# A change to a kernel

A Trainium2 kernel in raw Bass. Each change is traced through the code before it is run; then its result is given, and at the end why.

## The inputs

From the reference program:

~~~python
kernel_name = 'mk_xattn_seq_d2_seqx_r4_15ef7e'
~~~

The reference program's inputs, by name, type and shape:

~~~text
x: float32 [2, 512, 512]
ctx_2048: float32 [2, 1024, 512]
mask_Bx1xSxS2_ff0: float32 [2, 1, 512, 1024]
L0_xattn_Wq: float32 [512, 512]
L0_xattn_bq: float32 [512]
L0_xattn_Wk: float32 [512, 128]
L0_xattn_bk: float32 [128]
L0_xattn_Wv: float32 [512, 128]
L0_xattn_bv: float32 [128]
L0_xattn_Wo: float32 [512, 512]
L0_xattn_bo: float32 [512]
L0_xattn_gamma: float32 [512]
L0_xattn_beta: float32 [512]
L1_xattn_ln1_scale: float32 [512]
L1_xattn_ln1_offset: float32 [512]
L1_xattn_wq1: float32 [512, 2048]
L1_xattn_bq1: float32 [2048]
L1_xattn_wk1: float32 [512, 2048]
L1_xattn_bk1: float32 [2048]
L1_xattn_wv1: float32 [512, 2048]
L1_xattn_bv1: float32 [2048]
L1_xattn_wo1: float32 [2048, 512]
L1_xattn_bo1: float32 [512]
L1_xattn_bias_k1: float32 [1, 1, 16, 128]
L1_xattn_bias_v1: float32 [1, 1, 16, 128]
L1_xattn_ln2_scale: float32 [512]
L1_xattn_ln2_offset: float32 [512]
L1_xattn_wq2: float32 [512, 2048]
L1_xattn_bq2: float32 [2048]
L1_xattn_wk2: float32 [512, 2048]
L1_xattn_bk2: float32 [2048]
L1_xattn_wv2: float32 [512, 2048]
L1_xattn_bv2: float32 [2048]
L1_xattn_wo2: float32 [2048, 512]
L1_xattn_bo2: float32 [512]
L1_xattn_bias_k2: float32 [1, 1, 16, 128]
L1_xattn_bias_v2: float32 [1, 1, 16, 128]
L1_xattn_ln_mlp_scale: float32 [512]
L1_xattn_ln_mlp_offset: float32 [512]
L1_xattn_w_fc1: float32 [512, 2048]
L1_xattn_b_fc1: float32 [2048]
L1_xattn_w_fc2: float32 [2048, 512]
L1_xattn_b_fc2: float32 [512]
~~~

## The kernel

This version passes the check below. Parts that the changes do not touch are left out, as marked.

~~~python
from contextlib import ExitStack
import numpy as np
import concourse.bass as bass
from concourse import mybir
F32 = mybir.dt.float32
F32R = mybir.dt.float32r
BF16 = mybir.dt.bfloat16
F16 = mybir.dt.float16
ALU = mybir.AluOpType
ACT = mybir.ActivationFunctionType
AX = mybir.AxisListType
P = 128
B, L, S, D = 2, 512, 1024, 512
# ... lines 14 to 62 left out
def build(nc, d):
    with ExitStack() as ctx:
# ... lines 65 to 88 left out
        ident = sb("ident", [P, P], F32)
# ... lines 90 to 140 left out
        wo = sb("wo", [P, 2, D], F32R, 2)
        proj = sb("proj", [P, 512], F32, 2)
        cT = [nc.alloc_sbuf_tensor_at(f"cT{i}", [P, L], F32R, offset=at[0] - (2 - i) * 2048) for i in range(2)]
        projected_at = at[0]
        kT = [sb(f"kT{h}_", [P, S], F32R, 2) for h in range(2)]
        qT = [sb(f"qT{h}_", [P, L], F32R, 2) for h in range(2)]
# ... lines 147 to 165 left out
        gT = [[sb(f"gT{k}{i}_", [P, L], F32R, 2) for i in range(2)] for k in range(2)]
# ... lines 167 to 169 left out
        w2 = (wo_even, wo)
        assert max(ends) <= nc.sbuf_usable_end, (max(ends), nc.sbuf_usable_end)
        ps_s = [ctx.enter_context(nc.psum_tensor(f"ps_s{i}", [P, S], F32)) for i in range(2)]
        ps_t = [ctx.enter_context(nc.psum_tensor(f"ps_t{i}", [P, 512], F32)) for i in range(2)]
        ps_m = [ctx.enter_context(nc.psum_tensor(f"ps_m{i}", [P, 512], F32)) for i in range(2)]
        ring1 = [*ps_t, *ps_m]
# ... lines 176 to 193 left out
        m_filled, m_free = sem("m_filled"), sem("m_free")
# ... lines 195 to 212 left out
        px_done, c_hi = sem("px_done"), sem("c_hi")
# ... lines 214 to 237 left out
        turn_banks = [*ps_t, ps_m[1]]
# ... lines 239 to 252 left out
        def turned_bank(c):
            return ps_s[c // 2][:, c % 2 * 512:(c % 2 + 1) * 512]
        @block.sync
        def _(sp):
# ... lines 257 to 261 left out
            def load_wob(b, f):
# ... lines 263 to 265 left out
                sp.dma_start(wob[f % 2][:], d["wo"][f, :, :, :]).then_inc(wob_in[f % 2], 16)
# ... lines 267 to 286 left out
            def batch(b, last):
# ... lines 288 to 322 left out
                def load_wo(f):
                    load_vo(b * VO_B + 2 * f + 1, d["wo"][f, :, :, :])
# ... lines 325 to 362 left out
                load_vo(b * VO_B + 2 * V_B, d["wo"][V_B, :, :, :])
                for fp in range(1, FPAIRS):
                    load_vo(b * VO_B + 2 * V_B + fp, d["wo"][V_B + fp, :, :, :])
# ... lines 366 to 398 left out
        def _(pool):
# ... lines 400 to 402 left out
            nc.gpsimd.memset(ident[:], 0.0).then_inc(const_made, 1)
            pool.wait_ge(const_made, 1)
            nc.gpsimd.affine_select(out=ident[:], in_=ident[:], compare_op=ALU.not_equal, fill=1.0, base=0,
# ... lines 406 to 421 left out
            def lo_o(use, w=wo):
# ... lines 423 to 572 left out
        def _(act):
# ... lines 574 to 586 left out
            def split_o(use, w=wo):
# ... lines 588 to 617 left out
            def batch(b, last):
# ... lines 619 to 658 left out
                for y in range(LAYERS):
                    act.wait_ge(row1_filled, LAYERS * b + y + 1)
                    copy(rows1[y][:], ps_t[y][:]).then_inc(row1_made, 1)
                for y in range(LAYERS):
# ... lines 663 to 689 left out
                    def hi_c(n):
                        act.wait_ge(proj_lo, V0 + V_PAIR + 2)
                        act.wait_ge(m_filled, rt + n + 1)
                        copy(cT[0][:], bank1(n)[:]).then_inc(c_hi, 1)
# ... lines 694 to 801 left out
                    turned(n + (L_T0 if more else E_T0), 4)
                    exp(6)
                    turned(n + (L_T1 if more else E_T1), 5)
                    exp(7)
                    extra_weights(1)
                    if more:
                        split_v(b * VO_B + 2 * f + 2)
                    turned(n + (L_T2 if more else E_T2), 6)
                    turned(n + (L_T3 if more else E_T3), 7)
                    if more:
                        hi_column(n + L_K0[0], 1, 0, k_half(0, 0))
                    hi_c(n + (L_PV1 if more else E_PV1))
                    if more:
                        hi_column(n + L_K0[1], 1, 0, k_half(0, 1))
                root(b * ROWS + 3)
                turn_hi(b * 3 + 2)
                split_o(b * VO_B + 2 * V_B, w2[0])
                def gelu(fp):
                    act.wait_ge(g_lo, (b * FPAIRS + fp) * 2 + 2)
                    for i in range(2):
                        act.wait_ge(bank_filled, b * U_B + U_B - U_MLP + 2 * fp + i + 1)
                        nc.scalar.activation(g[i][:], ps_m[i][:], ACT.Gelu,
                                             bias=colf[:, fp * 2 + i:fp * 2 + i + 1]).then_inc(bank_free, 1)
                    for i in range(2):
                        act.wait_ge(bank_free, b * U_B + U_B - U_MLP + 2 * fp + i + 3)
                        copy(gT[fp % 2][i][0][:], g[i][:]).then_inc(g_hi, 1)
                gelu(0)
                split_o(b * VO_B + 2 * V_B + 1, w2[1])
                for fp in range(1, FPAIRS):
                    more = fp % 2 == 1 and fp < FPAIRS - 1
                    if more:
                        split_qk(b * QK_B + 2 + V_B + fp // 2, 0)
                    gelu(fp)
                    if fp + 1 < FPAIRS:
                        act.wait_ge(mlp_out, b * FPAIRS + fp + 2)
                        split_o(b * VO_B + 2 * V_B + fp + 1, w2[(fp + 1) % 2])
                    if more:
                        split_qk(b * QK_B + 2 + V_B + fp // 2, 1)
                    if fp == 5 and not last:
                        hi_kv(b + 1)
                        hi_ctx(b + 1, 0)
                        hi_ctx(b + 1, 1)
                    if fp == 6 and not last:
                        hi_ctx(b + 1, 2)
                        hi_ctx(b + 1, 3)
                if not last:
                    hi_x(b + 1)
            for b in range(B):
                batch(b, b == B - 1)
        @block.tensor
        def _(pe):
            def passes(out, lhs, rhs, n_tiles, start=True, stop=True):
                for c in range(n_tiles):
                    for i, (x, y) in enumerate(PASSES):
                        mm = nc.tensor.matmul(out, lhs(x, c), rhs(y, c), start=start and c == 0 and i == 0,
                                              stop=stop and c == n_tiles - 1 and i == 2)
                return mm
            def normed(outs, ws, k):
                for i, c in enumerate(TURN_ORDER):
                    pe.wait_ge(h_hi, CT * k + i + 1)
                    for out, w in zip(outs, ws):
                        for x in range(2):
                            nc.tensor.matmul(out, w(x, c), hT[0][:, c, :], start=i == 0 and x == 0, stop=False)
                pe.wait_ge(h_lo, CT * (k + 1))
                last = []
                for out, w in zip(outs, ws):
                    for i, c in enumerate(TURN_ORDER):
                        mm = nc.tensor.matmul(out, w(0, c), hT[1][:, c, :], start=False, stop=i == CT - 1)
                    last.append(mm)
                return last
            def free(n):
                pe.wait_ge(bank_free, n + 1)
            def turn(k, src, ready=None):
                for lt in range(LT):
                    if ready is not None:
                        pe.wait_ge(ln_done, ready + lt + 1)
                    for c in TURN_ORDER:
                        mm = nc.tensor.transpose(turned_bank(c)[:, lt * P:(lt + 1) * P],
                                                 src[:, lt, c * P:(c + 1) * P], ident[:])
                        if lt == LT - 1:
# ... lines 882 to 887 stand in the diff
                nb = b * U_B
                pe.wait_ge(kv_lo, b + 1)
                for i in range(2):
                    free(nb + i)
                def add_k(i, c, x, y, start=False, stop=False):
                    return nc.tensor.matmul(ps_m[i][:], w0kv[x][:, c, 0:P], ctxT[y][:, c, i * 512:(i + 1) * 512],
                                            start=start, stop=stop)
                for c in range(CT):
                    pe.wait_ge(in_hi, b * (CT + 2) + 1 + c + 1)
                    for i in range(2):
                        add_k(i, c, 0, 0, start=c == 0)
                        add_k(i, c, 1, 0)
                for c in range(CT):
                    if c < CT - 1:
                        pe.wait_ge(ctx_lo, b * (CT - 1) + c + 1)
                    else:
                        pe.wait_ge(x_lo, 2 * b + 1)
                    for i in range(2):
                        mm = add_k(i, c, 0, 1, stop=c == CT - 1)
                        if c == CT - 1:
                            mm.then_inc(bank_filled, 1)
                def project_q0(i):
                    free(nb + P_Q[i])
                    passes(ps_m[P_Q[i] % 2][:], lambda x, c: w0q[x][:, c, i * P:(i + 1) * P],
                           lambda y, c: hT[y][:, c, :], CT).then_inc(bank_filled, 1)
                def project_v0(i):
                    if i >= 2:
                        pe.wait_ge(v32_even, 4 * b + i - 1)
                        pe.wait_ge(v32_done, b * 5 + i)
                    for s in range(2):
                        st = 2 * i + s
                        mm = passes(ps_t[i % 2][:, s * 256:(s + 1) * 256],
                                    lambda x, c: ctxT[x][:, c, st * P:(st + 1) * P],
                                    lambda y, c: w0kv[y][:, c, :], CT)
                    mm.then_inc(v0_filled, 1)
                for i in range(2):
                    project_v0(i)
                pe.wait_ge(x_lo, 2 * b + 2)
                pe.wait_ge(w0q_lo, CT * b + 1)
                project_q0(0)
                for i in range(2, 4):
                    project_v0(i)
                for i in range(1, 4):
                    pe.wait_ge(w0q_lo, CT * b + i + 1)
                    project_q0(i)
                pe.wait_ge(stack_in, 16 * 18 * (b + 1))
                pe.wait_ge(v32_even, 4 * (b + 1))
                pe.wait_ge(v32_done, b * 5 + 5)
                apart()
                t0, u0, g0 = b * STEPS0, b * UNITS0, b * (STEPS0 // GROUPS)
                def place(t):
                    kp, lt = divmod(t // UNIT, LT)
                    return 2 * kp + t % UNIT // GROUPS, lt, t % GROUPS
                def scores0(t):
                    kv, lt, gr = place(t)
                    if t >= 2:
                        pe.wait_ge(max0_done, t0 + t - 1)
                    for n in range(2):
                        mm = nc.tensor.matmul(ps_s[t % 2][:, n * 512:(n + 1) * 512],
                                              q_stack[:, kv * GROUPS + gr, lt * P:(lt + 1) * P],
                                              k_stack[:, kv, n * 512:(n + 1) * 512],
                                              start=True, stop=True)
                    mm.then_inc(s0_filled, 1)
                def turned0(t):
                    pe.wait_ge(exp0_done, t0 + t + 1)
                    for q in range(2):
                        before = half_before(t, q)
                        if before is not None:
                            pe.wait_ge(t0_copied[before[1]], t0 + before[0] + 1)
                        elif bank_of_half[2 * t + q] == 2:
                            pe.wait_ge(bank_free, nb + U_PROJ0 + 2)
                        for s in range(4):
                            st = 4 * q + s
                            mm = nc.tensor.transpose(half0(t, q)[:, s * P:(s + 1) * P],
                                                     p0[t % 2][:, st * P:(st + 1) * P], ident[:])
                        mm.then_inc(t0_filled[q], 1)
                def values0(t, i):
                    kv, lt, _ = place(t)
                    u, e = t // UNIT, t % UNIT // GROUPS
                    if e == 0 and i == 0 and u >= 1:
# ... lines 968 to 978 left out
                    if i == 3 and e == 1:
                        pe.wait_ge(r0_done, u0 + u + 1)
                        nc.tensor.transpose(inverse0(u), r0[u % 2][:].rearrange("p h d -> p (h d)"),
                                            ident[:]).then_inc(rb0_filled, 1)
# ... lines 983 to 998 left out
                for y in range(LAYERS):
                    nc.tensor.matmul(ps_t[y][:], ones[:], acc[:, y, :], start=True, stop=True)\
# ... lines 1001 to 1010 left out
                for y in range(LAYERS):
# ... lines 1012 to 1042 left out
                    def turned(n, t):
                        pe.wait_ge(exp_done, T + t + 1)
                        for q in range(2):
                            free1(n + q)
                            for s in range(4):
                                st = 4 * q + s
                                mm = nc.tensor.transpose(bank1(n + q)[:, s * P:(s + 1) * P],
                                                         p[t % 2][:, st * P:(st + 1) * P], ident[:])
# ... lines 1051 to 1066 left out
                    def output(ns, h, of, lts):
                        freed(of)
                        for n, lt in zip(ns, lts):
                            free1(n)
                            passes(bank1(n)[:], lambda x, c: cT[x][:, lt * P:(lt + 1) * P],
                                   lambda q, c: wo[q][:, h, :], 1).then_inc(m_filled, 1)
# ... lines 1073 to 1103 left out
                    turned(s0 + S_T[0], 0)
                    scores(2)
                    turned(s0 + S_T[1], 1)
                    scores(3)
                    project_v(s0 + S_V3, 3)
                    turned(s0 + S_T[2], 2)
                    turned(s0 + S_T[3], 3)
                    freed(s0 + S_Q1)
                    scores(4)
                    scores(5)
                    def body(pr, first):
                        nonlocal T, V0, rt
                        f, x = f0 + pr, x0 + 2 * pr
                        it = b * V_B + f
                        T, V0, rt = it * STEPS, it * V_PAIR, b * M_B + pr * M_PAIR
                        n = M_LOOP[y]
                        if first:
                            freed(s0 + S_T[3] + 1)
                            values(n + PV0, 0)
                        else:
                            freed(n - M_PAIR + K1[1])
                            scores(4)
                            project_v(n + V2, 2)
                            scores(5)
                            project_v(n + V3, 3)
                        scores(6)
                        scores(7)
                        if not first:
                            values(n + PV0, 0, x - 1)
                        pe.wait_ge(qk_lo, 2 * (b * QK_B + 2 + f) + 3)
                        project_q(n + Q0, 0)
                        pe.wait_ge(qk_lo, 2 * (b * QK_B + 2 + f) + 4)
                        project_k(n + K0[0], 0, 0)
                        project_k(n + K0[1], 0, 1)
                        pe.wait_ge(vo_lo, b * VO_B + 2 * f + 3)
                        output([n + o for o in OUT0], 0, n + PV0, range(LT))
                        freed(n + K0[1])
                        scores(8)
                        project_q(n + Q1, 1)
                        scores(9)
                        project_k(n + K1[0], 1, 0)
                        scores(10)
                        scores(11)
                        values(n + PV1, 1, x)
                        project_k(n + K1[1], 1, 1)
                        output([n + o for o in OUT1], 1, n + PV1, range(LT))
                        pe.wait_ge(vo_lo, b * VO_B + 2 * f + 4)
                        project_v(n + V[0], 0)
                        project_v(n + V[1], 1)
                    body(0, True)
                    with pe.Fori(1, PAIRS - 1) as pr:
                        body(pr, False)
                    f, x = f0 + PAIRS - 1, x0 + X_LAYER
                    it = b * V_B + f
                    T, V0, rt = it * STEPS, it * V_PAIR, b * M_B
                    n = M_TAIL[y]
                    more = y + 1 < LAYERS
                    out0, out1 = ([n + o for o in (L_OUT0 if more else E_OUT0)],
                                  [n + o for o in (L_OUT1 if more else E_OUT1)])
                    freed(n - M_PAIR + K1[1])
                    scores(4)
                    project_v(n + L_V2, 2)
                    scores(5)
                    project_v(n + L_V3, 3)
                    scores(6)
                    scores(7)
                    values(n + (L_PV0 if more else E_PV0), 0, x - 1)
                    turned(n + (L_T0 if more else E_T0), 4)
                    turned(n + (L_T1 if more else E_T1), 5)
                    pe.wait_ge(vo_lo, b * VO_B + 2 * f + 3)
                    lts = LT if more else LT - 1
                    output(out0[:lts], 0, n + (L_PV0 if more else E_PV0), range(lts))
                    turned(n + (L_T2 if more else E_T2), 6)
                    turned(n + (L_T3 if more else E_T3), 7)
                    if more:
                        pe.wait_ge(qk_lo, 2 * (b * QK_B + 2 + f) + 4)
                        project_k(n + L_K0[0], 0, 0)
                    else:
                        output(out0[lts:], 0, n + E_PV0, range(lts, LT))
                    freed(n + (L_T3 if more else E_T3) + 1)
# ... lines 1184 to 1189 stand in the diff
                            project_k(n + L_K1[i], 1, i)
# ... lines 1191 to 1197 stand in the diff
                    pe.wait_ge(qk_lo, 2 * (b * QK_B + 1 + V_B + fp // 2) + slot + 3)
                    for i in range(2):
                        free(n0 + 2 * fp + i)
                    ws = [lambda x, c, i=i: wa[x][:, slot, c, i * P:(i + 1) * P] for i in range(2)]
                    if fp == 0:
                        for mm in normed([ps_m[i][:] for i in range(2)], ws, b * TURNS + 2):
                            mm.then_inc(bank_filled, 1)
                        return
                    for i in range(2):
                        passes(ps_m[i][:], ws[i], lambda q, c: hT[q][:, c, :], CT).then_inc(bank_filled, 1)
                def product(fp):
                    pe.wait_ge(vo_lo, b * VO_B + 2 * V_B + fp + 2)
                    for i in range(2):
                        pe.wait_ge(g_lo, (b * FPAIRS + fp) * 2 + i + 3)
                        for lt in range(LT):
                            mm = passes(ps_s[lt // 2][:, (lt % 2) * 512:(lt % 2 + 1) * 512],
                                        lambda x, c: gT[fp % 2][i][x][:, lt * P:(lt + 1) * P],
                                        lambda q, c: w2[fp % 2][q][:, i, :], 1,
# ... lines 1216 to 1221 stand in the diff
                    product(fp)
        @block.vector
        def _(dve):
            step = [0, 0]
            def link(ins):
                step[1] += 1
                ins.then_inc(dve_step, 1)
                dve.wait_ge(dve_step, step[0] + step[1])
            def apart():
                dve.sem_inc(apart_dve, 1)
            sub = ALU.subtract
            dve.sem_inc(bank_free, 2)
            dve.sem_inc(m_free, RING1)
            dve.sem_inc(pb_done, 2)
            dve.sem_inc(g_lo, 2)
            dve.sem_inc(batch_done, 1)
            def lo_ctx(b):
                dve.wait_ge(in_hi, b * (CT + 2) + CT + 1)
                nc.vector.tensor_tensor(ctxT[1][:, CT - 1, :], st_ctx[:, CT - 1, :], f32(ctxT[0][:, CT - 1, :]), sub)\
                    .then_inc(x_lo, 1)
            def lo_x(b):
                dve.wait_ge(in_hi, (b + 1) * (CT + 2))
                flat = [t.rearrange("p c n -> p (c n)") for t in (hT[1][:], st_x[:], f32(hT[0][:]))]
                nc.vector.scalar_tensor_tensor(out=flat[0], in0=flat[1], scalar=SCALE0, in1=flat[2],
                                               op0=ALU.mult, op1=sub).then_inc(x_lo, 1)
            nc.vector.memset(v32[:], 0.0).then_inc(v32_done, 1)
            dve.wait_ge(in_hi, 1)
            nc.vector.tensor_tensor(w0kv[1][:], st_kv[:], f32(w0kv[0][:]), sub).then_inc(kv_lo, 1)
            for c in range(CT - 1):
                dve.wait_ge(in_hi, 1 + c + 1)
                nc.vector.tensor_tensor(ctxT[1][:, c, :], st_ctx[:, c, :], f32(ctxT[0][:, c, :]), sub)\
                    .then_inc(ctx_lo, 1)
            lo_ctx(0)
            dve.wait_ge(const_in, 16 * 6)
            nc.vector.tensor_scalar(cols0q[:], cols0[:, 0:4], SCALE0, None, ALU.mult).then_inc(cols_scaled, 1)
            for y in range(LAYERS):
                of_k, bias_k = [cols[:, (4 * y + i) * HEADS:(4 * y + i + 1) * HEADS] for i in (1, 2)]
                nc.vector.tensor_tensor(of_k, of_k, bias_k, sub).then_inc(col_done, 1)
            nc.vector.tensor_tensor(bvr[:, 0, :], bvr[:, 0, :], bvr[:, 1, :], sub).then_inc(bv_made, 1)
            lo_x(0)
            dve.wait_ge(col_done, LAYERS)
            def summed(add, free, n):
                for lt in range(LT + 1):
                    if lt < LT:
                        add(lt)
                    if lt > 0:
                        dve.wait_ge(free, n + lt)
                        apart()
                        mm = nc.vector.bn_stats(stats[:, lt - 1, :], x_res[:, lt - 1, :])
                link(mm)
                apart()
            def norm(k, eps):
                for lt in range(LT):
                    mm = nc.vector.bn_aggr(mean_var[:, lt, :], stats[:, lt, :])
                link(mm)
                nc.vector.tensor_scalar(lnv[:, 0, :], mean_var[:, :, 1], eps, 0.25, ALU.add, ALU.mult).then_inc(var_done, 1)
                dve.wait_ge(sqrt_done, k + 1)
                link(nc.vector.reciprocal(lnv[:, 2, :], lnv[:, 1, :]))
                link(nc.vector.tensor_tensor(lnv[:, 2, :], lnv[:, 2, :], lnv[:, 0, :], ALU.mult))
                link(nc.vector.tensor_tensor(lnv[:, 3, :], lnv[:, 2, :], lnv[:, 1, :], ALU.add))
                link(nc.vector.reciprocal(lnv[:, 4, :], lnv[:, 3, :]))
            def normal(out, lt):
                return nc.vector.tensor_scalar(out[:, lt, :], x_res[:, lt, :], mean_var[:, lt, 0:1],
                                               lnv[:, 4, lt:lt + 1], sub, ALU.mult)
            def tokens_normal():
                for lt in range(LT):
                    normal(h_tok, lt).then_inc(ln_done, 1)
            def features(k, col, between=None):
                def column(i, c):
                    if isinstance(col, int):
                        return lnc[:, col + i * CT + c:col + i * CT + c + 1]
                    return lnc[:, bass.ds(col + i * CT + c, 1)]
                for i, c in enumerate(TURN_ORDER):
                    dve.wait_ge(turn_filled, CT * k + i + 1)
                    nc.vector.tensor_scalar(h_fea[:, c, :], turned_bank(c), column(0, c), column(1, c),
                                            ALU.mult, ALU.add).then_inc(h_done, 1)
                    if i == 0 and between is not None:
                        between()
                for i in range(2, CT):
                    c = TURN_ORDER[i]
                    dve.wait_ge(h_hi, CT * k + i + 1)
                    nc.vector.tensor_tensor(hT[1][:, c, :], h_fea[:, c, :], f32(hT[0][:, c, :]), sub).then_inc(h_lo, 1)
            def batch(b, last):
# ... lines 1305 to 1325 left out
                for i in range(4):
# ... lines 1327 to 1329 left out
                    bank = ps_t[i % 2][:].rearrange("p (s n) -> p s n", s=2)[:, :, P:256]
                    for e in range(2):
                        of = v32[:, 2 * i:2 * i + 2, :, :].rearrange("p s (k e) d -> p s k e d", e=2)[:, :, :, e, :]
                        nc.vector.tensor_tensor(
                            of[:, :, :, e * HD:(e + 1) * HD],
                            bank.rearrange("p s (k e d) -> p s k e d", e=2, d=HD)[:, :, :, e, :],
# ... lines 1336 to 1389 left out
                for y in range(LAYERS):
# ... lines 1391 to 1425 left out
                    def lo_c(n, g):
                        dve.wait_ge(c_hi, h0 + g + 1)
                        nc.vector.tensor_tensor(cT[1][:], bank1(n)[:], f32(cT[0][:]), sub).then_inc(m_free, 1)
# ... lines 1429 to 1595 left out
def laid_out(inputs):
# ... lines 1597 to 1618 left out
    d["wo"] = np.concatenate([w.reshape(-1, 2, P, D).transpose(0, 2, 1, 3) for w in (*both("wo"), i["L1_xattn_w_fc2"])])
# ... lines 1620 to 1623 left out
    norms = [np.stack([i[f"L1_xattn_ln{n}_{w}"].reshape(CT, P).T for w in ("scale", "offset")], axis=1)
# ... lines 1625 to 1642 left out
~~~

## The check

Each version is built for the chip and then run in the instruction-level simulator with its race detector on. The run must end, and the outputs must be finite and agree with the reference within bounds. A version can fail by a data race, a semaphore race, a deadlock, NaN or inf, wrong values, a read of memory that it has not written, or a refusal by the build. The simulator fills memory that was never written with NaN and refuses most reads of bytes that still belong to an earlier tile.

## Change 1, to the kernel above

~~~diff
--- before.py
+++ after.py
@@ -882,6 +882,9 @@
                             mm.then_inc(turn_filled, 1)
             def apart():
                 pe.sem_inc(apart_pe, 1)
+            def idle_products(bank, count):
+                for _ in range(count):
+                    nc.tensor.matmul(bank, cT[0][:, 0:P], wo[0][:, 0, :], start=True, stop=True)
             pe.wait_ge(const_made, 2)
             pe.sem_inc(mlp_out, 2)
             with pe.Fori(0, B) as b:
@@ -1184,6 +1187,8 @@
                     values(n + (L_PV1 if more else E_PV1), 1)
                     if more:
                         project_k(n + L_K0[1], 0, 1)
+                    if not more:
+                        idle_products(turned_bank(0), 4)
                     output(out1, 1, n + (L_PV1 if more else E_PV1), range(LT))
                     if more:
                         for i in range(2):
@@ -1191,7 +1196,9 @@
                         pe.wait_ge(vo_lo, b * VO_B + 2 * f + 4)
                         project_v(n + L_V[0], 0)
                 n0 = nb + U_B - U_MLP
+                idle_products(turned_bank(0), 19)
                 turn(b * TURNS + 2, h_tok, (b * 3 + 2) * LT)
+                idle_products(ps_t[0][:], 3)
                 pe.wait_ge(m_free, (b + 1) * M_B + RING1)
                 def hidden(fp):
                     slot = fp % 2
@@ -1216,6 +1223,7 @@
                                         start=fp == 0 and i == 0, stop=fp == FPAIRS - 1 and i == 1)
                     mm.then_inc(mlp_out, 1)
                 hidden(0)
+                idle_products(ps_t[0][:], 5)
                 for fp in range(FPAIRS):
                     if fp + 1 < FPAIRS:
                         hidden(fp + 1)
~~~

### Trace

1. The diff, in order.
   - It adds `idle_products(bank, count)`: start/stop matmuls with stationary `cT[0][:, 0:P]` and moving `wo[0][:, 0, :]`.
   - In the last layer's tail, 4 of them go into `turned_bank(0)`, after `values(..PV1.., 1)` and before `output(out1, ...)`.
   - 19 go into `turned_bank(0)` before `turn`.
   - 3 go into `ps_t[0]` after `turn`.
   - 5 go into `ps_t[0]` after `hidden(0)`.
   - No semaphore, wait or allocation is added.

2. Operand legality. `cT[0]` is `[P, L]` F32R, so `0:P` gives 128×128. `wo[0]` is `[P, 2, D]` F32R, so `[:, 0, :]` gives 128×512. The output is 512 fp32 = 2048 bytes, one PSUM bank, since `turned_bank(0)` is `ps_s[0][:, 0:512]`. PASSES already multiplies these two kinds of tensor in `output`. Legal.

3. The 4 products, destination. Is `ps_s[0]` still being read? With T as the tail's base, `scores(6)` is the last user of the even bank pair in the tail. `turned(.., 6)` holds PE on `exp_done >= T + 7`, and `turned(.., 7)` holds it on T + 8. Both precede the products, so the exponentials have read both pairs. The destination is free.

4. The 4 products, source `cT[0]`. Who writes it? ACT's `hi_c(n + E_PV1)` does: `act.wait_ge(m_filled, rt + n + 1)` followed by `copy(cT[0][:], bank1(n)[:]).then_inc(c_hi, 1)`. Its input is the bank that `values(n + E_PV1, 1)` fills. The increment inside `values` is in left-out lines, but the wait's index is that bank's and the copy reads it.

5. Order on PE at y = LAYERS-1, batch 0: `turned` 7, the held-back `output(out0[lts:], 0, ...)`, `freed`, `values(.., 1)`, four idle products, `output(out1, 1, ...)`. The consumer wait is the first line of `output`: `freed(of)`, which tracks `m_free` raised by `lo_c` after `c_hi`. It stands after all four products, so they read `cT[0][:, 0:128]` with nothing demanding that `c_hi` has risen.

6. Could the other direction order them, with ACT waiting until the products finish? Once the `values` bank is counted in `m_filled`, ACT may start the copy. The idle products raise nothing, and the count that `hi_c` waits for is raised by `values`, in front of them. The other gate, `proj_lo >= V0 + V_PAIR + 2`, concerns `proj`, which shares its bytes with `cT` (offset `at[0] - (2 - i) * 2048`). It follows value projections made before this point and cannot follow a product issued after `values`. ACT's `turned` copies precede `hi_c` and end with banks filled earlier. The PE read and the ACT write of the same 512 bytes per partition are unordered both ways. The Trainium skill's overview says engines run in parallel and synchronize only through semaphores. This is a race in batch 0's last tail.

7. The 19 products. `cT[0]` was completed before `output(out1)` passed `freed`. The destination `ps_s[0]` has no printed later reader before `turn`, and `turn` is also PE writing, in program order. No collision appears at this destination. Later reuse of `wo` is taken up in step 9.

8. The 3 products into `ps_t[0]` stand before `pe.wait_ge(m_free, (b + 1) * M_B + RING1)`. Does DVE still read an output of `out1` there? `turn` waits `ln_done` up to `ready + 4`. `tokens_normal` raises it from statistics taken over all four `x_res` tiles, which `summed` adds first. Those adds are the readers of the output banks, so the `ln_done` wait covers them. The suspicion closes. `turn_banks` is another list with `ps_t` in it, but `turned_bank` addresses only `ps_s`.

9. The 5 products after `hidden(0)` read `wo[0]`. `w2 = (wo_even, wo)`, and ACT runs `gelu(0)` then `split_o(b * VO_B + 2 * V_B + 1, w2[1])`, which rewrites `wo`. `gelu(0)` waits on `bank_filled` from `hidden(0)`, which comes before the five products. They increment nothing. The split's inner waits are left out, but none can be signalled by these products directly; the next PE increments come from `hidden(1)`, whose own readiness does not bind this split in any printed line. A second likely race, on `wo[0]`.

10. Weighing. No added wait exists, so nothing can deadlock, and the finite products land in banks that are later restarted or not read again, so values would probably survive. The fault met first is the read of `cT[0]` beside ACT's `hi_c` copy: PE's next wait stands behind the products and ACT's wait is met by `values` in front of them. The race detector is expected to report it on any schedule. The `wo[0]` overlap follows later in the same batch.

Verdict before the run: it fails with a data race (chance of passing: 4 in 100).

### Result

The version failed with a data race.

~~~text
RaceCondition: Single-core race (core 0)
WRITE(cT0_118) without proper synchronization with prior op READ(cT0_118) which is PE instruction #7266, but this WRITE is only synchronized with PE instructions through #7262.
Prior Instruction I-12210 :  PE Matmult out=[dt.float32@ps_s0_set:[[1024, 128], [1, 512]]] in=[dt.float32r@wo0_114_set:[[1024, 128], [1, 512]], dt.float32r@cT0_118_set:[[512, 128], [1, 128]]] start_tensor_calc=True stop_tensor_calc=True tile_size=(128, 128) tile_position=(0, 0) 
Current Instruction I-3963 : ACT Activation wait:S[m_filled]>=348 out=[dt.float32r@cT0_118_set:[[512, 128], [1, 512]]] in=[dt.float32@ps_m1_set:[[512, 128], [1, 512]], 0, 1, 0] func=ActivationFunctionType.Copy  update:S[c_hi]++1
~~~

## Trying a fix

Steps 4 to 6 found it: the read at PE #7266 ends four products behind #7262, all that ACT's `m_filled>=348` covers before it writes `cT0_118`. Operands stable over each window are needed: `wo[0]` for the first 26 products; step 9's five need another, such as `hT[0]`.

~~~diff
--- before.py
+++ after.py
@@ -883,7 +883,7 @@
             def apart():
                 pe.sem_inc(apart_pe, 1)
-            def idle_products(bank, count):
+            def idle_products(bank, count, of=wo[0]):
                 for _ in range(count):
-                    nc.tensor.matmul(bank, cT[0][:, 0:P], wo[0][:, 0, :], start=True, stop=True)
+                    nc.tensor.matmul(bank, of[:, 0, 0:P], of[:, 0, :], start=True, stop=True)
             pe.wait_ge(const_made, 2)
             pe.sem_inc(mlp_out, 2)
@@ -1224,5 +1224,5 @@
                     mm.then_inc(mlp_out, 1)
                 hidden(0)
-                idle_products(ps_t[0][:], 5)
+                idle_products(ps_t[0][:], 5, hT[0])
                 for fp in range(FPAIRS):
                     if fp + 1 < FPAIRS:
~~~

No product reads `cT[0]` now. `wo[0]` stays whole until `split_o` into `w2[1]`, which `gelu(0)` holds behind `hidden(0)`, after the first 26 products. The last five read `hT[0]`, which `normed` has awaited and later `hidden` calls still read. No count or allocation changes. The remaining risk is a hidden fault at the `ps_t[0]` destination, or a left-out writer; both look unlikely. Chance of passing: 88 in 100.

The patched version passed the check.

The race detector reported nothing in this run; the version was not run on a chip. The patch cures the fault: the idle products no longer read `cT[0]`, and no wait is added. All 31 products of a batch keep their places and banks; only their operands change. The five products after `hidden(0)` do not need `hT[0]` in particular: another legal operand would serve if PE has already awaited its writes, its bytes still belong to it and no other engine writes it there. The switch to `hT[0]` was not tested alone, so the race on `wo[0]` is not proven. That `hT[0]` stays unwritten there rests partly on left-out writers such as `hi_x`, and that `wo[0]` stays unwritten beside the first 26 products rests partly on left-out calls and waits of `split_o`.

## Why change 1 failed

The rule comes from the message: a write needs synchronization with the prior read. The Trainium skill's overview agrees that engines are ordered only by semaphores. Before the change, the printed PE reads of `cT` stood in `output`, behind `freed(of)`, and raised `m_filled` themselves.

On a chip (not run) the overlap would be real, but only the idle products read the unsettled bytes. Their results in `ps_s[0]` are overwritten by `turn`, and no printed line reads them first. The ACT copy itself takes nothing from them, so output harm is unlikely and the objection is essentially the checker's.

The trace in hindsight. The verdict before the run was right. Steps 4 to 6 decided it, and the run bears them out. The trace took the body of `freed` and the increment inside `values` from left-out lines; the `m_filled` wait in the message agrees with the latter. The race on `wo[0]` in step 9 was never reported by a run and remains likely, since it rests partly on the unseen waits of `split_o`. The patched version does not have it, because its five products after `hidden(0)` read `hT[0]`.

To carry over. When filler matmuls are added to keep TensorE busy, check their source operands as well as their output bank. Another engine's write to a source may be released by an increment issued before the filler.
